# A change to a kernel

A Trainium2 kernel in Tile for eight cores. Each change is traced through the code before it is run; then its result is given, and at the end why.

## The reference

~~~python
import numpy as np
import jax
import jax.numpy as jnp
def _softmax(x, axis=-1):
    return jax.nn.softmax(x, axis=axis)
def _gelu(x):
    return jax.nn.gelu(x, approximate=True)
def _silu(x):
    return jax.nn.silu(x)
def _sigmoid(x):
    return jax.nn.sigmoid(x)
def _layernorm(x, axis=-1, eps=1e-05):
    m = jnp.mean(x, axis=axis, keepdims=True)
    v = jnp.var(x, axis=axis, keepdims=True)
    return (x - m) / jnp.sqrt(v + eps)
def _scatter_add(tgt, idx, src, axis=0):
    return tgt.at[idx].add(src)
def _segment_sum(src, seg, n):
    return jax.ops.segment_sum(src, seg, n)
kernel_name = 'mk_adj_preln_d2_adj_r2_3fe8db'
def setup_float32(seed: int=0):
    np.random.seed(seed)
    _w = jnp.asarray
    def _rec_inputs():
        import jax
        import jax.numpy as jnp
        _gk = jax.random.key(0)
        x = -0.0005207 + 1.001 * jax.random.normal(jax.random.fold_in(_gk, 1), (4096, 128), jnp.float32)
        _w = (1.0 + jnp.arange(4096, dtype=jnp.float32)) ** (-0.5)
        _w = _w / _w.mean()
        _pij = jnp.clip(0.000976562 * _w[:, None] * _w[None, :], 0.0, 1.0)
        _a = jax.random.uniform(jax.random.fold_in(_gk, 2), (4096, 4096)) < _pij
        _a = jnp.logical_or(_a, jnp.eye(4096, dtype=bool))
        _af = _a.astype(jnp.float32)
        _af = _af * jax.random.uniform(jax.random.fold_in(_gk, 3), (4096, 4096), jnp.float32, 0.05, 1)
        adj = _af
        return (x, adj)
    x, adj = _rec_inputs()
    def _L0_gnn_setup():
        import jax, jax.numpy as jnp
        import numpy as np
        N, DIM = (8192, 128)
        def _gru_cell(x, h, W_ih, W_hh, b_ih, b_hh):
            gi = x @ W_ih.T + b_ih
            gh = h @ W_hh.T + b_hh
            i_r, i_z, i_n = jnp.split(gi, 3, axis=-1)
            h_r, h_z, h_n = jnp.split(gh, 3, axis=-1)
            r = jax.nn.sigmoid(i_r + h_r)
            z = jax.nn.sigmoid(i_z + h_z)
            n = jnp.tanh(i_n + r * h_n)
            return (1.0 - z) * n + z * h
        key = jax.random.key(0)
        ks = jax.random.split(key, 8)
        states = jax.random.normal(ks[0], (N, DIM), dtype=jnp.float32)
        adj = jax.random.uniform(ks[1], (N, N), dtype=jnp.float32)
        s = 1.0 / np.sqrt(DIM)
        W_msg = jax.random.uniform(ks[2], (DIM, DIM), minval=-s, maxval=s, dtype=jnp.float32)
        b_msg = jax.random.uniform(ks[3], (DIM,), minval=-s, maxval=s, dtype=jnp.float32)
        W_ih = jax.random.uniform(ks[4], (3 * DIM, DIM), minval=-s, maxval=s, dtype=jnp.float32)
        W_hh = jax.random.uniform(ks[5], (3 * DIM, DIM), minval=-s, maxval=s, dtype=jnp.float32)
        b_ih = jax.random.uniform(ks[6], (3 * DIM,), minval=-s, maxval=s, dtype=jnp.float32)
        b_hh = jax.random.uniform(ks[7], (3 * DIM,), minval=-s, maxval=s, dtype=jnp.float32)
        return {'states': states, 'adj': adj, 'W_msg': W_msg, 'b_msg': b_msg, 'W_ih': W_ih, 'W_hh': W_hh, 'b_ih': b_ih, 'b_hh': b_hh}
    _L0_gnn_all = _L0_gnn_setup()
    _L0_gnn_in = {k: v for k, v in _L0_gnn_all.items() if k in ('W_msg', 'b_msg', 'W_ih', 'W_hh', 'b_ih', 'b_hh')}
    del _L0_gnn_all
    def _L1_gnn_setup():
        import jax, jax.numpy as jnp
        import numpy as np
        N = 4096
        D = 128
        EPS = 1e-07
        NEG = -1000000000.0
        key = jax.random.key(0)
        kx, ka, kb = jax.random.split(key, 3)
        x = jax.random.normal(kx, (N, D), dtype=jnp.float32)
        adj = jax.random.randint(ka, (N, N), 0, 2).astype(jnp.float32)
        adj = adj.at[jnp.arange(N), jnp.arange(N)].set(1.0)
        beta = jax.random.uniform(kb, (1,), dtype=jnp.float32)
        return {'x': x, 'adj': adj, 'beta': beta}
    _L1_gnn_all = _L1_gnn_setup()
    _L1_gnn_in = {k: v for k, v in _L1_gnn_all.items() if k in ('beta',)}
    del _L1_gnn_all
    return {'x': x, 'adj': adj, 'L0_gnn_W_msg': _L0_gnn_in['W_msg'], 'L0_gnn_b_msg': _L0_gnn_in['b_msg'], 'L0_gnn_W_ih': _L0_gnn_in['W_ih'], 'L0_gnn_W_hh': _L0_gnn_in['W_hh'], 'L0_gnn_b_ih': _L0_gnn_in['b_ih'], 'L0_gnn_b_hh': _L0_gnn_in['b_hh'], 'L1_gnn_beta': _L1_gnn_in['beta']}
def reference_float32(x, adj, L0_gnn_W_msg, L0_gnn_b_msg, L0_gnn_W_ih, L0_gnn_W_hh, L0_gnn_b_ih, L0_gnn_b_hh, L1_gnn_beta):
    import jax
    import jax.numpy as jnp
    def _L0_gnn_ref(states, adj, W_msg, b_msg, W_ih, W_hh, b_ih, b_hh):
        import jax, jax.numpy as jnp
        import numpy as np
        N, DIM = (8192, 128)
        def _gru_cell(x, h, W_ih, W_hh, b_ih, b_hh):
            gi = x @ W_ih.T + b_ih
            gh = h @ W_hh.T + b_hh
            i_r, i_z, i_n = jnp.split(gi, 3, axis=-1)
            h_r, h_z, h_n = jnp.split(gh, 3, axis=-1)
            r = jax.nn.sigmoid(i_r + h_r)
            z = jax.nn.sigmoid(i_z + h_z)
            n = jnp.tanh(i_n + r * h_n)
            return (1.0 - z) * n + z * h
        agg = adj @ states
        msg = jax.nn.relu(agg @ W_msg.T + b_msg)
        return _gru_cell(msg, states, W_ih, W_hh, b_ih, b_hh)
    def _L1_gnn_ref(x, adj, beta):
        import jax, jax.numpy as jnp
        import numpy as np
        N = 4096
        D = 128
        EPS = 1e-07
        NEG = -1000000000.0
        norm2 = jnp.linalg.norm(x, axis=1, keepdims=True)
        cos = beta * (x @ x.T) / (norm2 @ norm2.T + EPS)
        masked = cos + (1.0 - adj) * NEG
        P = jax.nn.softmax(masked, axis=1)
        return P @ x
    h = jnp.maximum(_layernorm(x, axis=-1), 0.0)
    x = x + _L0_gnn_ref(h, adj, L0_gnn_W_msg, L0_gnn_b_msg, L0_gnn_W_ih, L0_gnn_W_hh, L0_gnn_b_ih, L0_gnn_b_hh)
    h = jnp.maximum(_layernorm(x, axis=-1), 0.0)
    x = x + _L1_gnn_ref(h, adj, L1_gnn_beta)
    return x
_drawn_inputs = setup_float32
def setup_float32(seed=0):
    import zlib
    import numpy as np
    out = dict(_drawn_inputs(seed))
    spreads = {}
    factors = {'L0_gnn_b_msg': 6.7, 'L0_gnn_b_ih': 2.681, 'L0_gnn_b_hh': 4.664}
    for name, (base, spread) in spreads.items():
        noise = np.random.default_rng([zlib.crc32(name.encode()), seed]).standard_normal(out[name].shape)
        drawn = base * np.exp(spread * noise) if base else spread * noise
        out[name] = jnp.asarray(drawn.astype(out[name].dtype))
    for name, factor in factors.items():
        out[name] = (out[name] * factor).astype(out[name].dtype)
    return out
def setup_inputs():
    return {k: jnp.asarray(v).astype(jnp.bfloat16) for k, v in setup_float32(0).items()}
def reference(**inputs):
    out = reference_float32(**{k: v.astype(jnp.float32) for k, v in inputs.items()})
    return jax.tree.map(lambda v: v.astype(jnp.bfloat16), out)
~~~

## The kernel

This version passes the check below.

~~~python
import re
import concourse.tile as tile
from concourse import mybir
BF = mybir.dt.bfloat16
F32 = mybir.dt.float32
ACTF = mybir.ActivationFunctionType
OP = mybir.AluOpType
ENG = mybir.EngineType
GROUPS = [list(range(8))]
CORES = ("core_a", "core_b", "hbm")
NEG = 1e9
N, D, T, R = 4096, 128, 4, 8
PW = 258
SAFE = 40.0
D_UNITS = [(0, 0), (0, 1), (1, 0), (1, 1), (1, 2), (3, 3)]
F_UNITS = [(0, 2), (0, 3), (1, 3), (2, 0), (2, 2), (2, 3), (3, 0), (3, 2)]
E_UNITS = [(t, q) for t in range(T) for q in range(T) if (t, q) not in D_UNITS + F_UNITS]
EF_UNITS = E_UNITS + F_UNITS
ORDER = """
    amax01 tr01@0 tr00@1 tr03@2 amax00 amax02 amax03 h_tr@3 amx0 tr02@4 ev03:ACT dg0:ACT ev02:ACT ev00:DVE xh
    ev01:DVE agg00@5 drow00 agg01 agg02 agg03 tr10@6 w_tr@2 tr11@1 aggc0:ACT h_cp w_cp amax11 ev10:DVE amb0@4 amax10
    agg10@0 msg0 tr13@3 ev11:ACT drow01 ambc0:DVE w_half amax13 relu0:ACT amax12 amx1 tr12@6 ev13:ACT gpre0 gate0
    dsub02:POOL tr20@2 rz0 ev12:ACT agg11 tr21@4 amax21 t1a0 w10:ACT v1a0 t1b0 nn0 ev20:ACT agg12 drow12 agg13
    wn0:POOL aggc1:ACT gpre1 v1b0:DVE amax22 msg1 amax23 dg1:DVE amax31 xn0:POOL ev21:ACT bst0 relu1:ACT tr22@1
    dsub03:POOL ev22:ACT tr23@5 bag0 gate1 amax20 agg20@3 amb1@6 pin00 uu0 sq0:ACT pwa0 agg21 rz1 ev23:ACT amax33
    pin10 agg22 tr32@2 w11:POOL amx2 pwb0 t1a1 agg23 drow11 v1a1 tr30@4 t1b1 n20:ACT nn1 v1b1:DVE tr31@0 ev32:DVE
    ambc1:ACT wn1:DVE amax30 xn1:POOL ntr0@1 aggc2:ACT msg2 gpre2 dg2:ACT bst1 ev30:ACT ncp0:DVE h20:POOL relu2:DVE
    snd0 bag1 tr33@5 gate2 pin01 ev31:ACT uu1 agg30@6 rz2 qcp0:DVE pwa1 ev33:ACT agg31 sq1:DVE pin11 w12:ACT t1a2
    v1a2 t1b2 pwb1 agg32 nn2 n21:ACT amb2@2 amax32 agg33 h21:DVE ntr1@1 wn2:DVE gpre3 amx3 v1b2:POOL xn2:DVE
    aggc3:ACT drow10 dg3:ACT ncp1:DVE bst2 snd1 ambc2:ACT bag2 msg3 pin02 oo0@4 relu3:ACT qcp1:ACT S001@3 uu2 pwa2
    sq2:DVE gate3 rz3 pin12 S000@0 amb3@5 t1a3 X001 oo1@1 S101@2 v1a3 w13:ACT pwb2 t1b3 ambc3:ACT S100@6 nn3 n22:DVE
    X000 ntr2@3 wn3:DVE O001 v1b3:POOL xn3:DVE h22:POOL S010@5 bst3 S110@0 ncp2:ACT qcp2:ACT snd2 bag3 pin03 uu3 X100
    S011@3 sq3:DVE pin13 X010 X101 S210@6 pwb3 dsub32:DVE X011 S111@5 O010 X110 O000 n23:DVE ntr3@2 dsub21:DVE pwa3
    S211@3 ncp3:ACT X210 S020@0 S121@2 S120@6 h23:POOL snd3 dsub13:DVE O011 qcp3:ACT X111 S311@5 drow33 X120
    dsub23:POOL O100 G020 dsub31:DVE X121 S021@6 dsub30:DVE X020 X311 O101 S031@2 G021 S331@0 X021 G031 S130@5 O110
    X211 S131@6 dsub22:POOL O120 X031 G130 S030@3 G131 X130 O020 X131 O111 S321@2 X331 G030 O121 O130 S300@5 dexp21
    O021 G321 G300 X030 S301@6 dsub20:POOL X300 G301 S310@0 O031 O131 S320@3 rc1 O030 S330@5 X301 fo1 S221@1 X310
    S200@6 so1 G320 X320 M210:POOL S230@0 rc0 fo0 X321 X330 G221 G200 O331 M211:POOL S220@4 O300 oo2@3 S201@2 G230
    so0 G220 dexp31 X221 X220 O330 O320 O301 wr1 X230 O321 O210 O211 G201 S231@5 X200 M310:DVE O220 G231 O221 O310
    M311:POOL O311 X201 X231 O230 O200 rc3 fo3 so3 O201 O231 rc2 fo2 so2 wr3
"""
def input_shard_spec():
    return {"x": (CORES, None), "adj": (CORES, None)}
class Plan:
    def __init__(self):
        self.items = {}
    def add(self, name, eng, dur, deps, fn=None, **kw):
        engs = eng if isinstance(eng, dict) else {eng: dur}
        self.items[name] = (next(iter(engs)), fn)
    def pool(self, name, bufs):
        pass
    def run(self):
        entries = [re.fullmatch(r"(\w+?)(?::([A-Z]+))?(?:@(\d))?", entry).groups() for entry in ORDER.split()]
        assert sorted(name for name, _, _ in entries) == sorted(n for n, (_, fn) in self.items.items() if fn)
        for name, eng, bank in entries:
            first, fn = self.items[name]
            self.bank = int(bank or 0)
            fn(eng or first)
def kernel(tc, ins, outs):
    nc = tc.nc
    out = outs[0]
    with (
        tc.sbuf_pool(name="const", bufs=1) as cp,
        tc.sbuf_pool(name="work", bufs=3) as wp,
        tc.sbuf_pool(name="prob", bufs=8) as pp,
        tc.psum_pool(name="pso", bufs=1) as po,
    ):
        hall = cp.tile([128, R, T * D], BF, name="hall")
        pieces = [cp.tile([128, R, PW], BF, name=f"piece{q}") for q in range(T)]
        oalls = [cp.tile([128, R, 2, D], BF, name=f"oall{q}") for q in range(T // 2)]
        banks = [po.tile([128, 512], F32, name=f"bank{k}") for k in range(7)]
        late = cp.tile([128, R, T * D], BF, name="late")
        with (
            tc.collective(replica_groups=GROUPS,
                          shared_outs=[hall[:]] + [p[:] for p in pieces] + [o[:] for o in oalls] + [late[:]],
                          sems=11) as cc,
        ):
          with tc.manual_schedule(engines={ENG.PE, ENG.DVE, ENG.Activation, ENG.Pool, ENG.SP}):
            def send_all(k, dst, src):
                inc = cc.remote_dma_broadcast_einops(dst, src, remote_sem=cc.sems[k], repeat="R p f -> S p R f")
                cc.wait_inc(cc.sems[k], inc, acquire=[dst])
            xt = cp.tile([128, T, D], BF, name="xt")
            nc.sync.dma_start(out=xt[:], in_=ins["x"].rearrange("(p t) d -> p t d", t=T))
            A = cp.tile([128, T, N], BF, name="A")
            adj_v = ins["adj"].rearrange("(p t) j -> t p j", t=T)
            def load_a(t, c):
                return nc.sync.dma_start(out=A[:, t, c * 2048:(c + 1) * 2048],
                                         in_=adj_v[t][:, c * 2048:(c + 1) * 2048])
            load_a(0, 0)
            load_a(0, 1)
            ones = cp.tile([128, 128], BF, name="ones")
            nc.vector.memset(ones[:], 1.0)
            wst = cp.tile([128, 7, 128], BF, name="wst")
            epst = cp.tile([128, 1], F32, name="epst")
            nc.vector.memset(epst[:], 1e-5)
            warm = cp.tile([128, 2], F32, name="warm")
            nc.scalar.activation(warm[:, 0:1], epst[:], ACTF.Sqrt)
            ident = cp.tile([128, 128], BF, name="ident")
            nc.gpsimd.memset(ident[:], 0.0)
            nc.gpsimd.affine_select(out=ident[:], in_=ident[:], compare_op=OP.not_equal, fill=1.0,
                                    base=0, pattern=[[-1, 128]], channel_multiplier=1)
            brow = cp.tile([128, 512], BF, name="brow")
            nc.vector.memset(brow[:], 0.0)
            bmc = cp.tile([128, 1], BF, name="bmc")
            beta = cp.tile([128, 1], BF, name="beta")
            nc.gpsimd.dma_start(out=brow[0:1, 0:384], in_=ins["L0_gnn_b_ih"][:].unsqueeze(0))
            nc.gpsimd.dma_start(out=brow[0:1, 384:512], in_=ins["L0_gnn_b_hh"][256:384].unsqueeze(0))
            nc.gpsimd.dma_start(out=brow[1:2, 0:256], in_=ins["L0_gnn_b_hh"][0:256].unsqueeze(0))
            nc.gpsimd.dma_start(out=bmc[:], in_=ins["L0_gnn_b_msg"][:].unsqueeze(1))
            nc.gpsimd.dma_start(out=beta[:], in_=ins["L1_gnn_beta"][:].unsqueeze(0).to_broadcast([128, 1]))
            mhalf = cp.tile([128, 4], F32, name="mhalf")
            nc.vector.memset(mhalf[:], -0.5)
            send = [cp.tile([128, PW], BF, name=f"send{t}") for t in range(T)]
            for _ in range(9):
                nc.tensor.matmul(banks[5][:], ones[:], ones[:].unsqueeze(1).to_broadcast([128, 4, 128]),
                                 start=True, stop=True)
            st = cp.tile([128, T, 6], F32, name="st")
            mv = cp.tile([128, T, 2], F32, name="mv")
            for t in range(T):
                nc.vector.bn_stats(st[:, t, :], xt[:, t, :])
            for t in range(T):
                nc.vector.bn_aggr(mv[:, t, :], st[:, t, :])
            sd = cp.tile([128, T], F32, name="sd")
            rstd = cp.tile([128, T], F32, name="rstd")
            nc.scalar.activation(sd[:], mv[:, :, 1], ACTF.Sqrt, bias=epst[:])
            xc = cp.tile([128, T, D], BF, name="xc")
            for t in (0, 1, 2):
                nc.vector.tensor_scalar(xc[:, t, :], xt[:, t, :], mv[:, t, 0:1], 0.0, op0=OP.subtract, op1=OP.max)
            nc.vector.reciprocal(rstd[:], sd[:])
            nc.vector.tensor_scalar(xc[:, 3, :], xt[:, 3, :], mv[:, 3, 0:1], 0.0, op0=OP.subtract, op1=OP.max)
            h = cp.tile([128, T, D], BF, name="h")
            nc.scalar.mul(h[:, 0, :], xc[:, 0, :], rstd[:, 0:1])
            nc.vector.tensor_scalar_mul(h[:, 1, :], xc[:, 1, :], rstd[:, 1:2])
            send_all(0, hall[:, :, 0:2 * D], h[:, 0:2, :].rearrange("p t d -> p (t d)"))
            nc.scalar.mul(h[:, 3, :], xc[:, 3, :], rstd[:, 3:4])
            last_h = nc.vector.tensor_scalar_mul(h[:, 2, :], xc[:, 2, :], rstd[:, 2:3])
            nc.scalar.activation(warm[:, 1:2], epst[:], ACTF.Tanh)
            send_all(10, hall[:, :, 2 * D:], h[:, 2:4, :].rearrange("p t d -> p (t d)"))
            for t in range(1, T):
                for c in range(2):
                    if (t, c) == (1, 1):
                        nc.sync.dma_start(out=wst[:, 0, :], in_=ins["L0_gnn_W_msg"][:, :])
                        nc.sync.dma_start(out=wst[:, 1:4, :], in_=ins["L0_gnn_W_ih"].rearrange("(p g) d -> p g d", g=3))
                        nc.sync.dma_start(out=wst[:, 4:7, :], in_=ins["L0_gnn_W_hh"].rearrange("(p g) d -> p g d", g=3))
                    ld = load_a(t, c)
                    tc.add_manual_dep(ld.ins, last_h.ins.name,
                                      mybir.DependencyInfo(mybir.DependencyClass.Sync, mybir.DependencyReason.DATA),
                                      reason="send first")
            for t in range(T):
                nc.gpsimd.memset(send[t][:, 128:130], 1.0)
            xh = cp.tile([128, T, D], F32, name="xh")
            wT = cp.tile([128, 7 * 128], BF, name="wT")
            bmf = cp.tile([128, 1], F32, name="bmf")
            bsc = cp.tile([128, 1], F32, name="bsc")
            sqb = cp.tile([128, 1], F32, name="sqb")
            flag = cp.tile([128, 1], mybir.dt.int32, name="flag")
            hT = cp.tile([128, T, 128], BF, name="hT")
            AT = cp.tile([128, T, T, R, 128], BF, name="AT")
            Av = A[:].rearrange("i t (r p q) -> i t r q p", r=R, q=T)
            x1 = cp.tile([128, T, D], F32, name="x1")
            qT = cp.tile([128, T, 128], BF, name="qT")
            am4 = cp.tile([128, T, 4], F32, name="am4")
            nam = cp.tile([128, T], F32, name="nam")
            Dr = cp.tile([128, len(D_UNITS), R, 128], BF, name="Dr")
            ET = cp.tile([128, len(EF_UNITS), R, 128], BF, name="ET")
            amB = cp.tile([128, T, 128], BF, name="amB")
            ob = cp.tile([128, T, D], BF, name="ob")
            rec = cp.tile([128, T], F32, name="rec")
            Ob = po.tile([128, 512], F32, name="Ob")
            O = [None, None, None, Ob[:, 0:129]]
            V = {}
            P = Plan()
            P.pool("tp", 4)
            P.pool("ch", 2)
            P.pool("P", 8)
            P.pool("EC", 3)
            P.pool("dT", 3)
            mm = lambda *a, **k: nc.tensor.matmul(*a, skip_group_check=True, **k)
            v, s, g_, pe = "DVE", "ACT", "POOL", "PE"
            def bank32():
                return banks[P.bank][:].rearrange("p (k i) -> p k i", k=4)
            def bank16():
                return banks[P.bank][:].bitcast(BF).rearrange("p (k i) -> p k i", k=8)
            def on(eng):
                return {v: nc.vector, g_: nc.gpsimd}[eng]
            def copy(eng, dst, src):
                if eng == v:
                    nc.vector.tensor_copy(dst, src)
                else:
                    nc.scalar.copy(dst, src)
            def w_tr(e):
                V["pw"] = bank16()
                for k in range(7):
                    nc.tensor.transpose(V["pw"][:, k, :], wst[:, k, :], ident[:])
            def w_cp(e):
                pw = V["pw"]
                copy(e, wT[:, 0:128], pw[:, 0, :])
                copy(e, wT[:, 128:512].rearrange("d (p g) -> d g p", g=3), pw[:, 1:4, :])
                copy(e, wT[:, 512:896].rearrange("d (p g) -> d g p", g=3), pw[:, 4:7, :])
            def w_half(e):
                nc.vector.tensor_scalar_mul(wT[:, 768:896], wT[:, 768:896], 0.5)
                nc.vector.tensor_scalar_mul(brow[0:1, 384:512], brow[0:1, 384:512], 0.5)
                nc.vector.tensor_scalar_mul(bsc[:], beta[:], 1.0 / NEG)
                nc.vector.tensor_mul(sqb[:], beta[:], beta[:])
                nc.vector.tensor_scalar(flag[:], sqb[:], SAFE * SAFE, None, op0=OP.is_gt)
                nc.vector.tensor_copy(bmf[:], bmc[:])
            def h_tr(e):
                V["ph"] = bank16()
                for t in range(T):
                    nc.tensor.transpose(V["ph"][:, t, :], h[:, t, :], ident[:])
            P.add("w_tr", pe, 0.46, [], w_tr, take="tp", release=11.1)
            P.add("w_cp", s, 0.9, ["w_tr"], w_cp, free=["w_tr"])
            P.add("w_half", v, 0.6, ["w_cp"], w_half, release=8.5)
            P.add("xh", v, 0.62, [], lambda e: nc.vector.scalar_tensor_tensor(
                xh[:], h[:], 0.5, xt[:], op0=OP.mult, op1=OP.add), release=5.2)
            P.add("h_tr", pe, 0.27, [], h_tr, take="tp", release=5.2)
            P.add("h_cp", v, 0.35, ["h_tr"], lambda e: copy(e, hT[:], V["ph"][:, 0:T, :]), free=["h_tr"])
            P.add("hall", "N0", 0.1, [], release=8.6)
            arrive = {(0, 0): 4.3, (0, 1): 5.6, (1, 0): 10.55, (1, 1): 12.9, (2, 0): 14.5, (2, 1): 16.1,
                      (3, 0): 17.7, (3, 1): 19.25}
            for (t, c), when in arrive.items():
                P.add(f"A{t}{c}", f"N{t}{c}", 0.1, [], release=when)
            def layer0(t):
                def tr(g):
                    def f(e):
                        ps = V["ps", t, g] = bank16()
                        for k in range(8):
                            nc.tensor.transpose(ps[:, k, :], Av[:, t, g * 2 + k % 2, k // 2, :], ident[:])
                    return f
                def ev(g):
                    return lambda e: copy(e, AT[:, t, :, g * 2:g * 2 + 2, :],
                                          V["ps", t, g][:].rearrange("p (q r) i -> p q r i", q=T))
                def agg(g):
                    def f(e):
                        if g == 0:
                            V["ch", t] = banks[P.bank]
                        for k in range(8):
                            q, r = k // 2, g * 2 + k % 2
                            nc.tensor.matmul(V["ch", t][:, 0:128], hall[:, r, q * D:(q + 1) * D], AT[:, t, q, r, :],
                                             start=(g == 0 and k == 0), stop=(g == 3 and k == 7))
                    return f
                for g in range(4):
                    P.add(f"tr{t}{g}", pe, 0.53, [f"A{t}{g // 2}"], tr(g), take="tp")
                    P.add(f"ev{t}{g}", {v: 0.6, s: 0.9}, 0, [f"tr{t}{g}"], ev(g), free=[f"tr{t}{g}"])
                for g in range(4):
                    P.add(f"agg{t}{g}", pe, 0.53, [f"ev{t}{g}", "hall"] + ([f"agg{t}{g - 1}"] if g else []), agg(g),
                          take="tp" if g == 0 else None)
                def w(name, width=128, dt=F32):
                    if (name, t) not in V:
                        V[name, t] = wp.tile([128, width], dt, name=name, bufs=4)
                    return V[name, t]
                def step(name, eng, dur, deps, fn, **kw):
                    P.add(f"{name}{t}", eng, dur, [f"{d}{t}" if f"{d}{t}" in P.items else d for d in deps],
                          fn, **kw)
                def aggc(e):
                    copy(e, w("aggT", 128, BF)[:], V["ch", t][:, 0:128])
                def msg(e):
                    mm(V["ch", t][:, 0:128], wT[:, 0:128], w("aggT")[:], start=True, stop=True)
                def gpre(e):
                    mm(Ob[:], ones[:], brow[:], start=True, stop=False)
                    mm(Ob[:, 0:256], hT[:, t, :], wT[:, 512:768], start=False, stop=False)
                    mm(Ob[:, 384:512], hT[:, t, :], wT[:, 768:896], start=False, stop=True)
                def relu(e):
                    if e == s:
                        nc.scalar.activation(w("msgT", 128, BF)[:], V["ch", t][:, 0:128], ACTF.Relu, bias=bmf[:])
                    else:
                        nc.vector.tensor_scalar(w("msgT", 128, BF)[:], V["ch", t][:, 0:128], bmf[:], 0.0,
                                                op0=OP.add, op1=OP.max)
                def gate(e):
                    mm(Ob[:, 0:384], w("msgT")[:], wT[:, 128:512], start=False, stop=True)
                def rz(e):
                    nc.scalar.activation(w("rz", 256)[:], Ob[:, 0:256], ACTF.Tanh, scale=0.5)
                def t1a(e):
                    nc.vector.scalar_tensor_tensor(w("t1")[:], w("rz")[:, 0:128], 1.0, Ob[:, 384:512],
                                                   op0=OP.add, op1=OP.mult)
                def t1b(e):
                    nc.vector.tensor_add(w("t1")[:], w("t1")[:], Ob[:, 256:384])
                def nn(e):
                    nc.scalar.activation(w("nn")[:], w("t1")[:], ACTF.Tanh)
                def w1(e):
                    if e == s:
                        nc.scalar.activation(w("w1")[:], w("rz")[:, 128:256], ACTF.Copy, bias=0.5, scale=-0.5)
                    else:
                        on(e).tensor_scalar(w("w1")[:], w("rz")[:, 128:256], -0.5, 0.5, op0=OP.mult, op1=OP.add)
                def v1a(e):
                    nc.vector.scalar_tensor_tensor(w("v1")[:], w("rz")[:, 128:256], 0.5, h[:, t, :],
                                                   op0=OP.mult, op1=OP.mult)
                def v1b(e):
                    on(e).tensor_add(w("v1")[:], w("v1")[:], xh[:, t, :])
                def wn(e):
                    on(e).tensor_mul(w("w1")[:], w("w1")[:], w("nn")[:])
                def xn(e):
                    on(e).tensor_add(x1[:, t, :], w("w1")[:], w("v1")[:])
                def bst(e):
                    nc.vector.bn_stats(w("st2", 6)[:], x1[:, t, :])
                def bag(e):
                    nc.vector.bn_aggr(w("mv2", 2)[:], w("st2")[:])
                def uu(e):
                    nc.vector.tensor_scalar(w("u")[:], x1[:, t, :], w("mv2")[:, 0:1], 0.0, op0=OP.subtract, op1=OP.max)
                def pin0(e):
                    nc.vector.tensor_scalar_add(w("pin", 2)[:, 0:1], w("mv2")[:, 1:2], 1e-5)
                def pwa(e):
                    nc.gpsimd.tensor_tensor(w("pout", 1)[:], w("pin")[:, 0:1], mhalf[:, 0:1], op=OP.pow)
                def sq(e):
                    if e == v:
                        nc.vector.scalar_tensor_tensor(w("usq")[:], w("u")[:], 1.0, w("u")[:], op0=OP.mult, op1=OP.mult,
                                                       accum_out=w("su", 1)[:])
                    else:
                        nc.scalar.activation(w("usq")[:], w("u")[:], ACTF.Square, accum_out=w("su", 1)[:])
                def pin1(e):
                    nc.vector.scalar_tensor_tensor(w("pin")[:, 1:2], w("pin")[:, 0:1], 1e-7, w("su")[:],
                                                   op0=OP.mult, op1=OP.add)
                def pwb(e):
                    nc.gpsimd.tensor_tensor(w("poun", 1)[:], w("pin")[:, 1:2], mhalf[:, 0:1], op=OP.pow)
                def n2(e):
                    if e == s:
                        nc.scalar.mul(w("n2", 128, BF)[:], w("u")[:], w("poun")[:])
                    else:
                        nc.vector.tensor_scalar_mul(w("n2", 128, BF)[:], w("u")[:], w("poun")[:])
                def h2(e):
                    if e == v:
                        nc.vector.tensor_scalar_mul(send[t][:, 0:128], w("u")[:], w("pout")[:])
                    elif e == g_:
                        nc.gpsimd.tensor_scalar(send[t][:, 0:128], w("u")[:], w("pout")[:], 0.0, op0=OP.mult, op1=OP.add)
                    else:
                        nc.scalar.mul(send[t][:, 0:128], w("u")[:], w("pout")[:])
                def ntr(e):
                    V["pn", t] = bank16()
                    nc.tensor.transpose(V["pn", t][:, 0, :], w("n2")[:], ident[:])
                def ncp(e):
                    copy(e, send[t][:, 130:258], V["pn", t][:, 0, :])
                def qcp(e):
                    if e == s:
                        nc.scalar.mul(qT[:, t, :], send[t][:, 130:258], bsc[:])
                    else:
                        nc.vector.tensor_scalar_mul(qT[:, t, :], send[t][:, 130:258], bsc[:])
                def snd(e):
                    send_all(1 + t, pieces[t][:], send[t][:])
                C = 2.0
                step("aggc", {s: 0.16, v: 0.2}, 0, [f"agg{t}3"], aggc, bias=C)
                step("msg", pe, 0.07, ["aggc", "w_cp"], msg, bias=C)
                step("gpre", pe, 0.48, ["h_cp", "w_half", f"agg{t}3"] + ([f"t1b{t - 1}"] if t else []), gpre, bias=C)
                step("relu", {v: 0.26, s: 0.25}, 0, ["msg", "w_half"], relu, bias=C, free=[f"agg{t}0"])
                step("gate", pe, 0.2, ["relu", "gpre"], gate, bias=C)
                step("rz", s, 0.26, ["gate"], rz, bias=C)
                step("t1a", v, 0.2, ["rz"], t1a, bias=C)
                step("t1b", v, 0.2, ["t1a"], t1b, bias=C)
                step("nn", s, 0.2, ["t1b"], nn, bias=C)
                step("w1", {v: 0.135, g_: 0.26, s: 0.2}, 0, ["rz"], w1, bias=C)
                step("v1a", v, 0.2, ["rz"], v1a, bias=C)
                step("v1b", {v: 0.2, g_: 0.41}, 0, ["v1a", "xh"], v1b, bias=C)
                step("wn", {v: 0.2, g_: 0.41}, 0, ["w1", "nn"], wn, bias=C)
                step("xn", {v: 0.2, g_: 0.41}, 0, ["wn", "v1b"], xn, bias=C)
                step("bst", v, 0.2, ["xn"], bst, bias=C)
                step("bag", v, 0.08, ["bst"], bag, bias=C)
                step("uu", v, 0.2, ["bag"], uu, bias=C)
                step("pin0", v, 0.07, ["bag"], pin0, bias=C)
                step("pwa", g_, 0.5, ["pin0"], pwa, bias=C)
                step("sq", {v: 0.22, s: 0.3}, 0, ["uu"], sq, bias=C)
                step("pin1", v, 0.07, ["pin0", "sq"], pin1, bias=C)
                step("pwb", g_, 0.5, ["pin1"], pwb, bias=C)
                step("n2", {v: 0.2, s: 0.29}, 0, ["pwb"], n2, bias=C)
                step("h2", {v: 0.2, s: 0.29, g_: 0.34}, 0, ["pwa", "uu"], h2, bias=C)
                step("ntr", pe, 0.07, ["n2"], ntr, take="tp", bias=C)
                step("ncp", {s: 0.16, v: 0.2}, 0, ["ntr"], ncp, free=[f"ntr{t}"], bias=C)
                step("qcp", {v: 0.16, s: 0.29}, 0, ["ncp"], qcp, bias=C)
                step("snd", g_, 0.3, ["h2", "ncp"], snd, bias=C)
                step("xfer", "Q", 1.47, ["snd"], None, release=18.3)
                step("got", f"N{t}", 0.35, ["xfer"], None)
                def amax(c):
                    def f(e):
                        junk = wp.tile([128, 1024], BF, name="junk", bufs=1)
                        nc.vector.tensor_scalar(junk[:], A[:, t, c * 1024:(c + 1) * 1024], -1.0, None,
                                                op0=OP.mult, op1=OP.min, accum_out=am4[:, t, c:c + 1])
                    return f
                def amx(e):
                    nc.vector.tensor_reduce(nam[:, t:t + 1], am4[:, t, :], op=OP.min, axis=mybir.AxisListType.X)
                def dg(e):
                    if e == s:
                        nc.scalar.mul(w("dg", 128, BF)[:], ident[:], nam[:, t:t + 1])
                    else:
                        nc.vector.tensor_scalar_mul(w("dg", 128, BF)[:], ident[:], nam[:, t:t + 1])
                def amb(e):
                    V["pb", t] = banks[P.bank]
                    nc.tensor.matmul(V["pb", t][:, 0:128], ones[:], w("dg")[:], start=True, stop=True)
                def ambc(e):
                    copy(e, amB[:, t, :], V["pb", t][:, 0:128])
                for c in range(4):
                    P.add(f"amax{t}{c}", v, 0.6, [f"A{t}{c // 2}"], amax(c))
                step("amx", v, 0.1, [f"amax{t}{c}" for c in range(4)], amx)
                step("dg", {v: 0.16, s: 0.29}, 0, ["amx"], dg)
                step("amb", pe, 0.07, ["dg"], amb, take="tp")
                step("ambc", {s: 0.16, v: 0.2}, 0, ["amb"], ambc, free=[f"amb{t}"])
            for t in range(T):
                layer0(t)
            cnt = [0] * T
            def unit(t, q):
                is_d, is_f = (t, q) in D_UNITS, (t, q) in F_UNITS
                def drow(e):
                    nc.gpsimd.tensor_scalar(Dr[:, D_UNITS.index((t, q)), :, :], Av[:, t, :, q, :], 1.0, nam[:, t:t + 1],
                                            op0=OP.mult, op1=OP.add)
                def dsub(e):
                    if is_f:
                        dst = ET[:, EF_UNITS.index((t, q)), :, :]
                    else:
                        V["dT", t, q] = wp.tile([128, R, 128], BF, name="dT", bufs=4)
                        dst = V["dT", t, q][:]
                    on(e).tensor_add(dst, AT[:, t, q, :, :],
                                         amB[:, t, :].unsqueeze(1).to_broadcast([128, R, 128]))
                def dexp(e):
                    nc.scalar.activation(ET[:, EF_UNITS.index((t, q)), :, :], V["dT", t, q][:], ACTF.Exp, scale=NEG)
                def smm(half):
                    def f(e):
                        S = V["S", t, q, half] = bank32()
                        for k in range(4):
                            r = half * 4 + k
                            nc.tensor.matmul(S[:, k, :], pieces[q][:, r, 130:258], qT[:, t, :],
                                             start=True, stop=not is_d)
                            if is_d:
                                nc.tensor.matmul(S[:, k, :], Dr[:, D_UNITS.index((t, q)), r, :], ident[:],
                                                 start=False, stop=True)
                    return f
                def ex(half):
                    def f(e):
                        S = V["S", t, q, half]
                        if is_f:
                            V["P", t, q, half] = pp.tile([128, 4, 128], BF, name="P")
                            nc.scalar.activation(V["P", t, q, half][:], S[:], ACTF.Exp, scale=NEG)
                        elif is_d:
                            V["P", t, q, half] = pp.tile([128, 4, 128], BF, name="P")
                            nc.scalar.activation(V["P", t, q, half][:], S[:], ACTF.Exp, scale=NEG)
                        else:
                            V["EC", t, q, half] = wp.tile([128, 4, 128], BF, name="EC", bufs=6)
                            nc.scalar.activation(V["EC", t, q, half][:], S[:], ACTF.Exp, scale=NEG)
                    return f
                def fadd(half):
                    def f(e):
                        nc.vector.tensor_add(V["S", t, q, half][:], V["S", t, q, half][:],
                                             ET[:, EF_UNITS.index((t, q)), half * 4:half * 4 + 4, :])
                    return f
                def pm(half):
                    def f(e):
                        V["P", t, q, half] = pp.tile([128, 4, 128], BF, name="P")
                        on(e).tensor_mul(V["P", t, q, half][:], V["EC", t, q, half][:],
                                             ET[:, EF_UNITS.index((t, q)), half * 4:half * 4 + 4, :])
                    return f
                def omm(half):
                    def f(e):
                        for k in range(4):
                            mm(O[t], V["P", t, q, half][:, k, :], pieces[q][:, half * 4 + k, 0:129],
                               start=(cnt[t] == 0), stop=(cnt[t] == 31))
                            cnt[t] += 1
                    return f
                u = f"{t}{q}"
                B = (T - t) * 0.6 + (T - q) * 0.1
                if is_d:
                    P.add(f"drow{u}", g_, 1.1, [f"amx{t}"], drow)
                elif is_f:
                    P.add(f"dsub{u}", {v: 0.6, g_: 2.07}, 0, [f"ambc{t}"] + [f"ev{t}{g}" for g in range(4)], dsub)
                else:
                    P.add(f"dsub{u}", {v: 0.6, g_: 2.07}, 0, [f"ambc{t}"] + [f"ev{t}{g}" for g in range(4)], dsub, take="dT")
                    P.add(f"dexp{u}", s, 0.95, [f"dsub{u}"], dexp, free=[f"dsub{u}"])
                for half in range(2):
                    x = f"{u}{half}"
                    P.add(f"S{x}", pe, 0.53 if is_d else 0.265, [f"qcp{t}", f"got{q}"] + ([f"drow{u}"] if is_d else []),
                          smm(half), take="tp", bias=B)
                    if is_f:
                        P.add(f"G{x}", v, 0.62, [f"S{x}", f"dsub{u}"], fadd(half), free=[f"S{x}"])
                        P.add(f"X{x}", s, 0.5, [f"G{x}"], ex(half), take="P")
                        P.add(f"O{x}", pe, 0.27, [f"X{x}", "t1b3" if t == 3 else f"oo{t}"], omm(half), free=[f"X{x}"])
                    elif is_d:
                        P.add(f"X{x}", s, 0.48, [f"S{x}"], ex(half), take="P", free=[f"S{x}"], bias=B)
                        P.add(f"O{x}", pe, 0.27, [f"X{x}", "t1b3" if t == 3 else f"oo{t}"], omm(half),
                              free=[f"X{x}"], bias=B)
                    else:
                        P.add(f"X{x}", s, 0.48, [f"S{x}"], ex(half), take="EC", free=[f"S{x}"], bias=B)
                        P.add(f"M{x}", {v: 0.34, g_: 1.11}, 0, [f"X{x}", f"dexp{u}"], pm(half), take="P", free=[f"X{x}"], bias=B)
                        P.add(f"O{x}", pe, 0.27, [f"M{x}", "t1b3" if t == 3 else f"oo{t}"], omm(half),
                              free=[f"M{x}"], bias=B)
            for t in range(T):
                for q in range(T):
                    unit(t, q)
            def fin(t):
                def oo(e):
                    O[t] = banks[P.bank][:, 0:129]
                def rc(e):
                    nc.vector.reciprocal(rec[:, t:t + 1], O[t][:, 128:129])
                def fo(e):
                    nc.vector.scalar_tensor_tensor(ob[:, t, :], O[t][:, 0:128], rec[:, t:t + 1], x1[:, t, :],
                                                   op0=OP.mult, op1=OP.add)
                def so(e):
                    send_all(5 + t, oalls[t // 2][:, :, t % 2, :], ob[:, t, :])
                def wr(e):
                    k = t // 2
                    nc.sync.dma_start(out=out.rearrange("(r p k t) d -> k p r t d", r=R, p=128, k=2)[k], in_=oalls[k][:])
                if t < 3:
                    P.add(f"oo{t}", f"V{t}", 0.0, [f"qcp{t}"], oo, take="tp")
                P.add(f"rc{t}", v, 0.08, [f"O{t}{q}{k}" for q in range(T) for k in range(2)], rc)
                P.add(f"fo{t}", v, 0.26, [f"rc{t}"], fo, free=[f"oo{t}"] if t < 3 else [])
                P.add(f"so{t}", g_, 0.3, [f"fo{t}"], so)
                P.add(f"xo{t}", "Q", 0.73, [f"so{t}"], None)
                if t % 2:
                    P.add(f"wr{t}", "SP", 0.9, [f"xo{t}", f"xo{t - 1}"], wr)
                    P.add(f"wq{t}", "Q", 1.46, [f"wr{t}"], None)
                    P.add(f"wz{t}", f"NZ{t}", 1.0, [f"wq{t}"], None)
            for t in range(T):
                fin(t)
            P.run()
          big = nc.values_load(flag[0:1, 0:1], min_val=0, max_val=1)
          with tc.If(big != 0):
            raw = AT[:].rearrange("p t q r i -> p (t q r i)")
            M = raw[:, 0:8192].bitcast(F32).rearrange("p (q r i) -> p q r i", q=T, r=R)
            Pr = raw[:, 8192:12288].rearrange("p (q r i) -> p q r i", q=T, r=R)
            PT = raw[:, 12288:16384].rearrange("p (q r i) -> p q r i", q=T, r=R)
            acc = banks[6][:, 0:129]
            mx = cp.tile([128, 1], F32, name="mx")
            for t in range(T):
                for q in range(T):
                    for half in range(2):
                        S = banks[2 * half + q % 2][:].rearrange("p (k i) -> p k i", k=4)
                        for k in range(4):
                            nc.tensor.matmul(S[:, k, :], qT[:, t, :], pieces[q][:, half * 4 + k, 130:258],
                                             start=True, stop=True)
                        nc.vector.scalar_tensor_tensor(M[:, q, half * 4:half * 4 + 4, :],
                                                       Av[:, t, half * 4:half * 4 + 4, q, :], nam[:, t:t + 1], S[:],
                                                       op0=OP.add, op1=OP.add)
                nc.vector.tensor_reduce(mx[:], raw[:, 0:8192].bitcast(F32), op=OP.max, axis=mybir.AxisListType.X)
                nc.vector.tensor_scalar_mul(mx[:], mx[:], -NEG)
                nc.scalar.activation(Pr, M, ACTF.Exp, bias=mx[:], scale=NEG)
                for q in range(T):
                    ps = banks[4 + q % 2][:].bitcast(BF).rearrange("p (k i) -> p k i", k=8)
                    for r in range(R):
                        nc.tensor.transpose(ps[:, r, :], Pr[:, q, r, :], ident[:])
                    nc.vector.tensor_copy(PT[:, q, :, :], ps[:])
                    for r in range(R):
                        mm(acc, PT[:, q, r, :], pieces[q][:, r, 0:129], start=(q + r == 0), stop=(q + r == T + R - 2))
                nc.vector.reciprocal(rec[:, t:t + 1], acc[:, 128:129])
                nc.vector.scalar_tensor_tensor(ob[:, t, :], acc[:, 0:128], rec[:, t:t + 1], x1[:, t, :],
                                               op0=OP.mult, op1=OP.add)
            send_all(9, late[:], ob[:].rearrange("p t d -> p (t d)"))
            nc.sync.dma_start(out=out.rearrange("(r p t) d -> p r (t d)", r=R, p=128), in_=late[:])
~~~

## The check

Each version is built for the chip and then run in the instruction-level simulator with its race detector on. The run must end, and the outputs must be finite and agree with the reference within bounds. A version can fail by a data race, a semaphore race, a deadlock, NaN or inf, wrong values, a read of memory that it has not written, or a refusal by the build. The simulator fills memory that was never written with NaN and refuses most reads of bytes that still belong to an earlier tile. Tile gives a tile its slot at its first write; tiles of one tag take their slots in the order in which the code first writes them, while other ready work may be reordered; a deadlock over slots is found when the kernel is built.

## Change 1, to the kernel above

~~~diff
--- before.py
+++ after.py
@@ -37,7 +37,7 @@
     O021 G321 G300 X030 S301@6 dsub20:POOL X300 G301 S310@0 O031 O131 S320@3 rc1 O030 S330@5 X301 fo1 S221@1 X310
     S200@6 so1 G320 X320 M210:POOL S230@0 rc0 fo0 X321 X330 G221 G200 O331 M211:POOL S220@4 O300 oo2@3 S201@2 G230
     so0 G220 dexp31 X221 X220 O330 O320 O301 wr1 X230 O321 O210 O211 G201 S231@5 X200 M310:DVE O220 G231 O221 O310
-    M311:POOL O311 X201 X231 O230 O200 rc3 fo3 so3 O201 O231 rc2 fo2 so2 wr3
+    M311:POOL O311 X201 X231 O230 O200 rc3 fo3 so3 O201 O231 rc2 fo2 so2 wr2 wr3
 """
 def input_shard_spec():
     return {"x": (CORES, None), "adj": (CORES, None)}
@@ -69,10 +69,11 @@
         pieces = [cp.tile([128, R, PW], BF, name=f"piece{q}") for q in range(T)]
         oalls = [cp.tile([128, R, 2, D], BF, name=f"oall{q}") for q in range(T // 2)]
         banks = [po.tile([128, 512], F32, name=f"bank{k}") for k in range(7)]
+        fold = cp.tile([64, R, 2, D], BF, name="fold")
         late = cp.tile([128, R, T * D], BF, name="late")
         with (
             tc.collective(replica_groups=GROUPS,
-                          shared_outs=[hall[:]] + [p[:] for p in pieces] + [o[:] for o in oalls] + [late[:]],
+                          shared_outs=[hall[:]] + [p[:] for p in pieces] + [o[:] for o in oalls] + [late[:], fold[:]],
                           sems=11) as cc,
         ):
           with tc.manual_schedule(engines={ENG.PE, ENG.DVE, ENG.Activation, ENG.Pool, ENG.SP}):
@@ -80,12 +81,13 @@
                 inc = cc.remote_dma_broadcast_einops(dst, src, remote_sem=cc.sems[k], repeat="R p f -> S p R f")
                 cc.wait_inc(cc.sems[k], inc, acquire=[dst])
             xt = cp.tile([128, T, D], BF, name="xt")
-            nc.sync.dma_start(out=xt[:], in_=ins["x"].rearrange("(p t) d -> p t d", t=T))
+            nc.sync.dma_start(out=xt[:, 0:3, :], in_=ins["x"][0:384].rearrange("(p t) d -> p t d", t=3))
+            nc.scalar.dma_start(out=xt[:, 3, :], in_=ins["x"][384:512])
             A = cp.tile([128, T, N], BF, name="A")
-            adj_v = ins["adj"].rearrange("(p t) j -> t p j", t=T)
+            adj_v = ins["adj"][0:384].rearrange("(p t) j -> t p j", t=3)
             def load_a(t, c):
                 return nc.sync.dma_start(out=A[:, t, c * 2048:(c + 1) * 2048],
-                                         in_=adj_v[t][:, c * 2048:(c + 1) * 2048])
+                                         in_=(adj_v[t] if t < 3 else ins["adj"][384:512])[:, c * 2048:(c + 1) * 2048])
             load_a(0, 0)
             load_a(0, 1)
             ones = cp.tile([128, 128], BF, name="ones")
@@ -156,7 +158,10 @@
             flag = cp.tile([128, 1], mybir.dt.int32, name="flag")
             hT = cp.tile([128, T, 128], BF, name="hT")
             AT = cp.tile([128, T, T, R, 128], BF, name="AT")
-            Av = A[:].rearrange("i t (r p q) -> i t r q p", r=R, q=T)
+            Ar = A[:].rearrange("i t (r j) -> i t r j", r=R)
+            A3 = Ar[:, :, :, 0:384].rearrange("i t r (p q) -> i t r q p", q=3)
+            def block(t, r, q):
+                return A3[:, t, r, q, :] if q < 3 else Ar[:, t, r, 384:512]
             x1 = cp.tile([128, T, D], F32, name="x1")
             qT = cp.tile([128, T, 128], BF, name="qT")
             am4 = cp.tile([128, T, 4], F32, name="am4")
@@ -225,7 +230,7 @@
                     def f(e):
                         ps = V["ps", t, g] = bank16()
                         for k in range(8):
-                            nc.tensor.transpose(ps[:, k, :], Av[:, t, g * 2 + k % 2, k // 2, :], ident[:])
+                            nc.tensor.transpose(ps[:, k, :], block(t, g * 2 + k % 2, k // 2), ident[:])
                     return f
                 def ev(g):
                     return lambda e: copy(e, AT[:, t, :, g * 2:g * 2 + 2, :],
@@ -397,7 +402,7 @@
             def unit(t, q):
                 is_d, is_f = (t, q) in D_UNITS, (t, q) in F_UNITS
                 def drow(e):
-                    nc.gpsimd.tensor_scalar(Dr[:, D_UNITS.index((t, q)), :, :], Av[:, t, :, q, :], 1.0, nam[:, t:t + 1],
+                    nc.gpsimd.tensor_scalar(Dr[:, D_UNITS.index((t, q)), :, :], block(t, slice(0, R), q), 1.0, nam[:, t:t + 1],
                                             op0=OP.mult, op1=OP.add)
                 def dsub(e):
                     if is_f:
@@ -480,6 +485,8 @@
             for t in range(T):
                 for q in range(T):
                     unit(t, q)
+            out_r = out.rearrange("(r i) d -> r i d", r=R)
+            out_3 = out_r[:, 0:384, :].rearrange("r (p t) d -> p r t d", t=3)
             def fin(t):
                 def oo(e):
                     O[t] = banks[P.bank][:, 0:129]
@@ -489,20 +496,31 @@
                     nc.vector.scalar_tensor_tensor(ob[:, t, :], O[t][:, 0:128], rec[:, t:t + 1], x1[:, t, :],
                                                    op0=OP.mult, op1=OP.add)
                 def so(e):
-                    send_all(5 + t, oalls[t // 2][:, :, t % 2, :], ob[:, t, :])
+                    if t < 3:
+                        send_all(5 + t, oalls[t // 2][:, :, t % 2, :], ob[:, t, :])
+                    else:
+                        half = ob[:, t, :].rearrange("(a w) d -> w a d", w=2)
+                        for k in range(2):
+                            inc = cc.remote_dma_broadcast_einops(fold[:, :, k, :], half[k], remote_sem=cc.sems[8],
+                                                                 repeat="R p f -> S p R f")
+                        cc.wait_inc(cc.sems[8], 2 * inc, acquire=[fold[:]])
                 def wr(e):
-                    k = t // 2
-                    nc.sync.dma_start(out=out.rearrange("(r p k t) d -> k p r t d", r=R, p=128, k=2)[k], in_=oalls[k][:])
+                    if t == 3:
+                        nc.sync.dma_start(out=out_r[:, 384:512, :].rearrange("r (a w) d -> a r w d", w=2), in_=fold[:])
+                    elif t == 2:
+                        nc.sync.dma_start(out=out_3[:, :, 2, :], in_=oalls[1][:, :, 0, :])
+                    else:
+                        nc.sync.dma_start(out=out_3[:, :, 0:2, :], in_=oalls[0][:])
                 if t < 3:
                     P.add(f"oo{t}", f"V{t}", 0.0, [f"qcp{t}"], oo, take="tp")
                 P.add(f"rc{t}", v, 0.08, [f"O{t}{q}{k}" for q in range(T) for k in range(2)], rc)
                 P.add(f"fo{t}", v, 0.26, [f"rc{t}"], fo, free=[f"oo{t}"] if t < 3 else [])
                 P.add(f"so{t}", g_, 0.3, [f"fo{t}"], so)
                 P.add(f"xo{t}", "Q", 0.73, [f"so{t}"], None)
-                if t % 2:
-                    P.add(f"wr{t}", "SP", 0.9, [f"xo{t}", f"xo{t - 1}"], wr)
-                    P.add(f"wq{t}", "Q", 1.46, [f"wr{t}"], None)
-                    P.add(f"wz{t}", f"NZ{t}", 1.0, [f"wq{t}"], None)
+                if t:
+                    P.add(f"wr{t}", "SP", 0.9, [f"xo{t}"] + ([f"xo{t - 1}"] if t == 1 else []), wr)
+                    P.add(f"wq{t}", "Q", 0.76 if t == 3 else 1.5, [f"wr{t}"], None)
+                    P.add(f"wz{t}", f"NZ{t}", 1.4, [f"wq{t}"], None)
             for t in range(T):
                 fin(t)
             P.run()
@@ -522,7 +540,7 @@
                             nc.tensor.matmul(S[:, k, :], qT[:, t, :], pieces[q][:, half * 4 + k, 130:258],
                                              start=True, stop=True)
                         nc.vector.scalar_tensor_tensor(M[:, q, half * 4:half * 4 + 4, :],
-                                                       Av[:, t, half * 4:half * 4 + 4, q, :], nam[:, t:t + 1], S[:],
+                                                       block(t, slice(half * 4, half * 4 + 4), q), nam[:, t:t + 1], S[:],
                                                        op0=OP.add, op1=OP.add)
                 nc.vector.tensor_reduce(mx[:], raw[:, 0:8192].bitcast(F32), op=OP.max, axis=mybir.AxisListType.X)
                 nc.vector.tensor_scalar_mul(mx[:], mx[:], -NEG)
@@ -538,4 +556,6 @@
                 nc.vector.scalar_tensor_tensor(ob[:, t, :], acc[:, 0:128], rec[:, t:t + 1], x1[:, t, :],
                                                op0=OP.mult, op1=OP.add)
             send_all(9, late[:], ob[:].rearrange("p t d -> p (t d)"))
-            nc.sync.dma_start(out=out.rearrange("(r p t) d -> p r (t d)", r=R, p=128), in_=late[:])
+            late_v = late[:].rearrange("p r (t d) -> p r t d", t=T)
+            nc.sync.dma_start(out=out_3, in_=late_v[:, :, 0:3, :])
+            nc.sync.dma_start(out=out_r[:, 384:512, :].rearrange("r p d -> p r d"), in_=late_v[:, :, 3, :])
~~~

### Trace

1. The diff, hunk by hunk.
 - `ORDER`: adds `wr2` before `wr3`.
 - Tiles: `fold` [64, R, 2, D] BF is added and appended to `shared_outs`.
 - Loads: `xt` arrives in two DMAs (SP for tiles 0 to 2, ACT for tile 3); `adj_v` covers rows 0 to 383 with t=3, and rows 384 to 511 feed A tile 3.
 - Views: `Av` becomes `Ar`, `A3` and `block(t, r, q)`.
 - `tr`, `drow` and the `If` body's `scalar_tensor_tensor`: read through `block`.
 - `out_r` and `out_3`: new DRAM views.
 - `so` for t=3: two broadcasts into `fold` on `cc.sems[8]`, one wait of `2 * inc`.
 - `wr`: three writes instead of two; `P.add` makes wr1, wr2 and wr3.
 - Late path: two output DMAs.

2. Does the assertion in `Plan.run` hold? `if t:` adds wr1, wr2 and wr3 with a function; `wq` and `wz` carry None and drop out of the right-hand side. `ORDER` holds `wr1` once, and the last line `so2 wr2 wr3`. The lists match.

3. Row mapping of x. Each shard has 512 rows. `ins["x"][0:384].rearrange("(p t) d -> p t d", t=3)` gives row 3p+t for t=0..2, shape [128, 3, 128], matching `xt[:, 0:3, :]`. Tile 3 receives row 384+p. First: p=0, t=0 is row 0. Middle: p=64, t=1 is row 193. Last: p=127, t=2 is row 383, then 384..511. All 512 rows are covered once. `bn_stats` for t=3 reads bytes written by the ACT-queue DMA; the printed code has no manual wait between any load and its reader, and Tile makes those from tile accesses. ENG.Activation is in the `manual_schedule` set, and DMAs issued from ACT are allowed.

4. Row mapping of A. `adj_v[t]` for t<3 takes rows 3p+t, and t=3 takes `ins["adj"][384:512]`. The conditional applies before the column slice because of the parentheses, so both forms are [128, 2048]. A's row tiles therefore match xt's.

5. Column mapping. Column j = 512r + local. `Ar` splits 4096 into 8 by 512. `A3` takes the first 384 as (p q), q=3: local 3p+q. For q=3, `Ar[:, t, r, 384:512]`: local 384+p. `hall[:, r, q*D:(q+1)*D]` at partition p holds rank r's h tile q, node 3p+q or 384+p. So `AT[:, t, q, r, :]` pairs with the right hall rows. Trips: g=0, k=0 gives r=0, q=0; g=1, k=5 gives r=3, q=2; g=3, k=7 gives r=7, q=3, the contiguous branch. Shapes are [128, 128] every time, the free step 3 or 1, with partitions in dim 0 stepping one row.

6. `drow` with `slice(0, R)`: `A3[:, t, 0:8, q, :]` is [128, 8, 128] with steps 512 and 3 elements; for q=3, as in unit (3,3), `Ar[:, 3, 0:8, 384:512]` is [128, 8, 128]. It matches `Dr[:, idx, :, :]`. GpSimd reads and writes SBUF only, so it is legal. `amax` runs over full rows, independent of column order. In the `If` body, `slice(half*4, half*4+4)` gives [128, 4, 128], matching M and S, with one PSUM input.

7. `send_all` pieces are unchanged: `pieces[q]` at partition p, rank r, holds node 3p+q or 384+p, which is how the AT and Dr operands are now indexed. Scores and output therefore stay paired.

8. The `fold` send. `ob[:, 3, :]` is [128, 128]; `"(a w) d -> w a d"` gives [2, 64, 128], and `half[k]` is partitions k, k+2, ..., k+126: 64 by 128, with dim 0 stepping two partitions. Is that legal? It is a DMA operand, not a compute one. The Trainium skill's DMA page says the partition comes from dim 0 alone and faults later dims that step partitions; here dim 0 alone steps them. The destination `fold[:, :, k, :]` is [64, 8, 128], which fits "S p R f" with p=64, f=128. The src and the dst agree in p.

9. Semaphore 8. Its old use was `send_all(5 + 3, ...)`, now replaced, so no other user remains (0, 10, 1..4, 5..7, 9). Two broadcasts of equal shape each add `inc`; the wait asks for `2 * inc`. Could the wait pass with part of the data missing? The skill's DMA page warns that a partial count with two DMAs on one semaphore proves nothing, but only when the wait is below the full total. Here the total is the sum of both, so every increment is needed. `inc` from k=1 equals that of k=0 by shape. The wait lines inside `wait_inc` are not printed; `acquire=[fold[:]]` names the whole tile.

10. Could a peer write `fold` before the local core is ready? No line touches `fold` earlier, it has its own slot in the bufs=1 pool, and it is listed in `shared_outs`. The two sends write disjoint k columns, and different ranks write disjoint R slots. The source `ob[:, 3, :]` is written by `fo3`, ahead of `so3` in `ORDER`, and next rewritten only in the `If`.

11. Output writes. `wr1`: `out_3[:, :, 0:2, :]` is [128, 8, 2, 128], equal to `oalls[0]`; tiles 0 and 1 were put at `oalls[0][:, :, 0 or 1, :]`. `wr2`: `out_3[:, :, 2, :]` from `oalls[1][:, :, 0, :]`, which so2 fills (t//2=1, t%2=0). `oalls[1][:, :, 1, :]` is now never written, and no line reads it. `wr3`: row 384+2a+w of rank r from `fold[a, r, w, :]`, which holds ob partition 2a+w: first a=0, w=0 is row 384; last a=63, w=1 is row 511. Both sides are [64, 8, 2, 128]. All 4096 rows are written once.

12. Order and hang. `so3` comes before `so2`, then `wr2`, `wr3` on SP. wr2 needs semaphore 7 and wr3 needs 8; both sends precede both writes on every core, so no cycle forms. `so0` and `so1` precede `wr1`.

13. Space in bytes per partition. Large constants: hall 8192, pieces 16512, oalls 8192, late 8192, A 32768, AT 32768, Dr 12288, ET 20480, making 139392. The other constants come to about 18756, giving 158148. Work pool: 4 × 5172 + 2048 + 8192 + 6144 = 37072. Prob: 8192. Sum 203412; fold adds 8 × 2 × 128 × 2 = 4096: 207508. Padding to 32 bytes adds 444 in const and 560 in work: 208512, against about 208 KiB. It fits, with about 4,300 to spare. PSUM stays at eight banks.

14. Late path. `late_v[:, :, 0:3, :]` is [128, 8, 3, 128], as `out_3`; the second DMA is [128, 8, 128] on both sides. Beta is drawn from [0, 1), so `big` is 0 with these inputs; the body still builds.

15. Weighing: no fault was found. The riskiest new access is the pair of partition-stepped broadcasts into the 64-partition `fold`, read by wr3; it is closed by `cc.wait_inc(cc.sems[8], 2 * inc, acquire=[fold[:]])`. The remaining doubt is whether the unprinted broadcast helper takes a source of 64 partitions at step two. A pass is the forecast.

Verdict before the run: it passes the check (chance of passing: 80 in 100).

### Result

The version passed the check.

## Why change 1 passed

A near version gave wrong values:

~~~text
AssertionError: relative error 3.532393e-01 > 2e-2
assert 0.35323931988847224 < 0.02
~~~

From that version to this one (the hunks that bear on the fault; 7 others are left out):

~~~diff
--- before.py
+++ after.py
@@ -82,10 +82,11 @@
                 cc.wait_inc(cc.sems[k], inc, acquire=[dst])
             xt = cp.tile([128, T, D], BF, name="xt")
-            nc.sync.dma_start(out=xt[:], in_=ins["x"].rearrange("(p t) d -> p t d", t=T))
+            nc.sync.dma_start(out=xt[:, 0:3, :], in_=ins["x"][0:384].rearrange("(p t) d -> p t d", t=3))
+            nc.scalar.dma_start(out=xt[:, 3, :], in_=ins["x"][384:512])
             A = cp.tile([128, T, N], BF, name="A")
-            adj_v = ins["adj"].rearrange("(p t) j -> t p j", t=T)
+            adj_v = ins["adj"][0:384].rearrange("(p t) j -> t p j", t=3)
             def load_a(t, c):
                 return nc.sync.dma_start(out=A[:, t, c * 2048:(c + 1) * 2048],
-                                         in_=adj_v[t][:, c * 2048:(c + 1) * 2048])
+                                         in_=(adj_v[t] if t < 3 else ins["adj"][384:512])[:, c * 2048:(c + 1) * 2048])
             load_a(0, 0)
             load_a(0, 1)
@@ -482,4 +486,6 @@
                 for q in range(T):
                     unit(t, q)
+            out_r = out.rearrange("(r i) d -> r i d", r=R)
+            out_3 = out_r[:, 0:384, :].rearrange("r (p t) d -> p r t d", t=3)
             def fin(t):
                 def oo(e):
@@ -491,18 +497,19 @@
                                                    op0=OP.mult, op1=OP.add)
                 def so(e):
+                    if t < 3:
+                        send_all(5 + t, oalls[t // 2][:, :, t % 2, :], ob[:, t, :])
+                    else:
+                        half = ob[:, t, :].rearrange("(a w) d -> w a d", w=2)
+                        for k in range(2):
+                            inc = cc.remote_dma_broadcast_einops(fold[:, :, k, :], half[k], remote_sem=cc.sems[8],
+                                                                 repeat="R p f -> S p R f")
+                        cc.wait_inc(cc.sems[8], 2 * inc, acquire=[fold[:]])
+                def wr(e):
                     if t == 3:
-                        ov = ob[:, 3, :].rearrange("(a w) d -> w a d", w=2)
-                        for w_ in range(2):
-                            inc = cc.remote_dma_broadcast_einops(fold[:, :, w_, :], ov[w_], remote_sem=cc.sems[8], repeat="R p f -> S p R f")
-                        cc.wait_inc(cc.sems[8], 2 * inc, acquire=[fold[:]])
-                    else:
-                        send_all(5 + t, oalls[t // 2][:, :, t % 2, :], ob[:, t, :])
-                def wr(e):
-                    k = t // 2
-                    if k == 0:
-                        nc.sync.dma_start(out=out.rearrange("(r p k t) d -> k p r t d", r=R, p=128, k=2)[k], in_=oalls[k][:])
-                    else:
-                        nc.sync.dma_start(out=out.rearrange("(r a e) d -> a r e d", r=R, a=64)[:, :, 6:8], in_=fold[:])
-                        nc.sync.dma_start(out=out.rearrange("(r p t) d -> t p r d", r=R, p=128)[2], in_=oalls[1][:, :, 0, :])
+                        nc.sync.dma_start(out=out_r[:, 384:512, :].rearrange("r (a w) d -> a r w d", w=2), in_=fold[:])
+                    elif t == 2:
+                        nc.sync.dma_start(out=out_3[:, :, 2, :], in_=oalls[1][:, :, 0, :])
+                    else:
+                        nc.sync.dma_start(out=out_3[:, :, 0:2, :], in_=oalls[0][:])
                 if t < 3:
                     P.add(f"oo{t}", f"V{t}", 0.0, [f"qcp{t}"], oo, take="tp")
~~~

The place most likely to break is the row map of tile 3 on its way out: the rows where `wr` puts `fold` must be the rows the loads took. Here `ins["x"][384:512]` gives partition p row 384+p, the two sends place partition 2a+w at `fold[a, :, w, :]`, and `out_r[:, 384:512, :].rearrange("r (a w) d -> a r w d", w=2)` writes row 384+2a+w. The load and the write agree.

The near version kept `"(p t) d -> p t d"` with t=4, so partition 2a+w of tile 3 is row 4(2a+w)+3 = 8a+4w+3, that is e=3 and e=7 of each eight. It wrote `[:, :, 6:8]`, rows 8a+6 and 8a+7. Row 8a+7 came out right. Row 8a+6 got row 8a+3's result and was then overwritten by the following tile 2 write. Row 8a+3 was written by nothing.

One row in eight is missing. If those rows count as zero, the expected relative error is about sqrt(1/8) = 0.3536; the message gives 0.3532. That the missing rows read as zero is likely, not shown. The deciding rule comes from the code: the store must invert the load's row map.

The trace in hindsight. The forecast was right. Step 11 decided it, resting on step 3: rows 384+2a+w from `fold[a, r, w, :]`, first 384, last 511, each row once. The space sum recounts: 207508 bytes, 208512 padded, about 4,300 spare. Step 9 left `wait_inc` unprinted: it only announces the count, and it is the later read of `fold` by `wr3` that waits for it. Step 15's doubt about a 64-partition source stepping two partitions is settled for the build and the simulator; a run on a chip was not run.

To carry over. When a change splits a tile's partitions into a folded store, compute the DRAM row of the first and last element from the load's view and again from the store's view, and check that every output row is written.
